# A change to a kernel

A Trainium2 kernel in raw Bass. Each change is traced through the code before it is run; then its result is given, and at the end why.

## The inputs

From the reference program:

~~~python
kernel_name = 'mk_gnn_resnorm_d4_gnn_r8_2f9f11'
~~~

The reference program's inputs, by name, type and shape:

~~~text
x: float32 [12500, 128]
src: int32 [200000]
dst: int32 [200000]
edge_attr_64: float32 [200000, 64]
edge_type_3: int32 [200000]
edge_weight: float32 [200000]
L0_gnn_bn1_gamma: float32 [128]
L0_gnn_bn1_beta: float32 [128]
L0_gnn_bn1_mean: float32 [128]
L0_gnn_bn1_var: float32 [128]
L0_gnn_W1: float32 [128, 128]
L0_gnn_b1: float32 [128]
L0_gnn_bn2_gamma: float32 [256]
L0_gnn_bn2_beta: float32 [256]
L0_gnn_bn2_mean: float32 [256]
L0_gnn_bn2_var: float32 [256]
L0_gnn_W2: float32 [256, 128]
L0_gnn_b2: float32 [128]
L1_gnn_We1: float32 [64, 128]
L1_gnn_be1: float32 [128]
L1_gnn_We2: float32 [128, 128]
L1_gnn_be2: float32 [128]
L1_gnn_Wt: float32 [1, 128]
L1_gnn_bt: float32 [128]
L1_gnn_Wn1: float32 [256, 128]
L1_gnn_bn1: float32 [128]
L1_gnn_Wn2: float32 [128, 128]
L1_gnn_bn2: float32 [128]
L2_gnn_W1: float32 [128, 128]
L2_gnn_b1: float32 [128]
L2_gnn_W2: float32 [128, 128]
L2_gnn_b2: float32 [128]
L3_gnn_Wq: float32 [128, 128]
L3_gnn_Wk: float32 [128, 128]
L3_gnn_Wv: float32 [128, 128]
L3_gnn_attn_lin: float32 [1, 4, 64]
L3_gnn_edge_embed_table: float32 [3, 128]
L3_gnn_Wout: float32 [128, 128]
L3_gnn_bout: float32 [128]
~~~

## The kernel

This version passes the check below. Parts that the changes do not touch are left out, as marked.

~~~python
import concourse.bass as bass
from concourse import mybir
from contextlib import ExitStack
F32, I32, BF16 = mybir.dt.float32, mybir.dt.int32, mybir.dt.bfloat16
ALU = mybir.AluOpType
ACT = mybir.ActivationFunctionType
AX = mybir.AxisListType
N, F, E = 12500, 128, 200000
H, HD, KINDS, EC = 4, 32, 3, 64
NP, NW, WB = 125, 100, 10
NPAIR = NW // (2 * WB)
TE = 128
FULL, REM = E // TE, E % TE
HB = 16
NPASS = -(-(FULL + 1) // (2 * HB))
NT = NPASS * 2 * HB
NCH = -(-(FULL + 1) // TE)
CHT, CHR = FULL // TE, FULL % TE
BP, BC = 112, NT // 112
PAD_DST, NO_KEY = 16000.0, 30000.0
ZERO_ROW = (TE - 1) * NT + NT - 1
SW = TE + 4
PAD_PLACE = 30000.0
BN_EPS, LN_EPS, DEN_EPS, MAX_FLOOR, FAR = 1e-3, 1e-5, 1e-10, -100.0, 2.0 ** 100
SLOPE = 0.2
RW = F + 2 * H
TW = F + H + KINDS * H
NACC = 99 * 128
AW = F + 4
NACCS = 4
CLEARS = 9
STOP_AFTER = None
class Count:
    def __init__(self, sem):
        self.sem, self.base = sem, 0
    def at(self, n):
        return self.base + n
    def close(self, n):
        self.base += n
class Chain:
    def __init__(self, eng, count, per=0, i=0):
        self.eng, self.count, self.offset, self.n = eng, count, per * i if per else 0, 0
    def link(self, instruction):
        self.n += 1
        instruction.then_inc(self.count.sem, 1)
        self.eng.wait_ge(self.count.sem, self.count.base + self.n + self.offset)
def gnn_kernel(nc, a, out):
    ctx = ExitStack()
    with ctx:
        build(nc, a, out, ctx)
def build(nc, a, out, ctx):
    def sb(name, shape, dt=F32, at=ctx):
        return at.enter_context(nc.sbuf_tensor(name, shape, dt))
    def dram(name, shape):
        return nc.dram_tensor(name, shape, F32, kind="Internal").ap()
    def count(name):
        return Count(ctx.enter_context(nc.semaphore(name)))
    x_state = [dram(f"x_state{n}", [N, F]) for n in range(2)]
    table = [dram(f"table{n}", [N, F]) for n in range(2)]
    table3 = dram("table3", [N, TW])
    runs = dram("runs", [TE * NT, F])
    runs3 = dram("runs3", [TE * NT, RW])
    keys = dram("keys", [NCH * TE, 2 * TE])
    starts_d = dram("starts_d", [NCH * TE, SW])
    src_rows = nc.dram_tensor("src_rows", [1, NT * TE], I32, kind="Internal").ap()
    primed = dram("primed", [8, 1])
    edge_before = dram("edge_before", [NP + 1, 1])
    by_run = dram("by_run", [NACC, F])
    acc = [dram(f"acc{k}", [NACC, AW]) for k in range(NACCS)]
    kd_edge = dram("kd_edge", [NCH * TE * TE + NP * TE, H])
    kd_rows = dram("kd_rows", [N, H])
    ident = sb("ident", [128, 128])
    iota_run = sb("iota_run", [128, 128])
    ones = sb("ones", [128, 128])
    kd_node = sb("kd_node", [NP, NW, H])
    zeros = sb("zeros", [128, 128])
    eps_ln = sb("eps_ln", [128, 1])
    src_T = sb("src_T", [128, NT + 2 * HB], I32)
    rank_T = sb("rank_T", [128, NT])
    carries = sb("carries", [128, NT])
    through = sb("through", [128, NT])
    last_row = sb("last_row", [BP, BC], I32)
    node_row = sb("node_row", [NP, NW + 2 * WB], I32)
    degree = sb("degree", [NP, NW])
    inv_count = sb("inv_count", [NP, NW])
    dinv = sb("dinv", [NP, NW])
    first_edge = sb("first_edge", [NP, NW])
    place = sb("place", [NP, NW + 2 * WB], I32)
    tile_place = sb("tile_place", [1, NT + 2 * HB], I32)
    idx_buf = sb("idx_buf", [128, 2, HB], I32)
    rank_buf = sb("rank_buf", [128, 2, HB])
    row_buf = sb("row_buf", [NP, 2, WB], I32)
    ps = ctx.enter_context(nc.psum_tensor("ps", [128, 8 * 512], F32))
    def bank(n, k=1):
        return ps[:, n * 512:(n + k) * 512]
    loaded = [count(f"loaded{s}") for s in range(2)]
    stored = [count(f"stored{s}") for s in range(2)]
    tab_stored = [count(f"tab_stored{s}") for s in range(2)]
    gathered = [count(f"gathered{s}") for s in range(4)]
    idx_ready = [count(f"idx_ready{s}") for s in range(4)]
    onehot_ready = [count(f"onehot_ready{s}") for s in range(2)]
    sums_ready = [count(f"sums_ready{s}") for s in range(2)]
    evacuated = [count(f"evacuated{s}") for s in range(2)]
    scattered = [count(f"scattered{k}") for k in range(NACCS)]
    window_in = [count(f"window_in{s}") for s in range(2)]
    counts_ready, counts_out, scatter_idx = count("counts_ready"), count("counts_out"), count("scatter_idx")
    dve_chain, act_chain, pool_chain = count("dve_chain"), count("act_chain"), count("pool_chain")
    half_searched = count("half_searched")
    stage_chains = count("update_chain"), count("norm_chain")
    pause = count("pause")
    setup_dma = count("setup_dma")
    names = ("agg_scaled x_turned x_turned_out agg_turned agg_turned_out product product_out residual "
             "variance deviation normed normed_turned normed_turned_out table_product table_out "
             "ea_turned ea_out gate_ready gate_out hid_ready hid_out ef_ready ef_out z_ready z_out msg_out "
             "pe_setup act_setup dve_setup pool_setup batch_done activated exponent exponent_out").split()
    c = {n: count(n) for n in names}
    every = [half_searched, *stage_chains, counts_ready, counts_out, scatter_idx, *idx_ready, *onehot_ready, *sums_ready, *evacuated, *c.values()]
    mat = {}
    with_cols = {}
    def weight(name, shape, src, pieces=None):
        t = sb("w_" + name, shape)
        mat[name] = t
        loads.append((t, src))
        return t
    loads = []
    for n in ("bn1_gamma", "bn1_beta", "bn1_mean", "bn1_var"):
        weight(n, [F, 1], a["L0_gnn_" + n].rearrange("(p o) -> p o", o=1))
    for n in ("bn2_gamma", "bn2_beta", "bn2_mean", "bn2_var"):
        weight(n, [F, 2], a["L0_gnn_" + n].rearrange("(o p) -> p o", o=2))
    for n, key in (("be1", "L1_gnn_be1"), ("be2", "L1_gnn_be2"), ("bt", "L1_gnn_bt"), ("gcn_b1", "L2_gnn_b1")):
        weight(n, [F, 1], a[key].rearrange("(p o) -> p o", o=1))
    for n, key in (("b1_rows", "L0_gnn_b1"), ("b2_rows", "L0_gnn_b2"), ("nb1_rows", "L1_gnn_bn1"),
                   ("nb2_rows", "L1_gnn_bn2"), ("gcn_b2_rows", "L2_gnn_b2"), ("bout_rows", "L3_gnn_bout")):
        weight(n, [128, F], a[key].partition_broadcast(128))
    weight("W1", [F, F], a["L0_gnn_W1"])
    weight("W2", [F, 2, F], a["L0_gnn_W2"].rearrange("(k p) n -> p k n", k=2))
    weight("We1", [EC, F], a["L1_gnn_We1"])
    weight("We2", [F, F], a["L1_gnn_We2"])
    weight("Wt", [1, F], a["L1_gnn_Wt"])
    weight("Wn1", [F, 2, F], a["L1_gnn_Wn1"].rearrange("(k p) n -> p k n", k=2))
    weight("Wn2", [F, F], a["L1_gnn_Wn2"])
    weight("gcn_W1", [F, F], a["L2_gnn_W1"])
    weight("gcn_W2", [F, F], a["L2_gnn_W2"])
    weight("Wq", [F, F], a["L3_gnn_Wq"])
    weight("Wk", [F, F], a["L3_gnn_Wk"])
    weight("Wv", [F, F], a["L3_gnn_Wv"])
    weight("Wout", [F, F], a["L3_gnn_Wout"])
    weight("a_q", [128, H, HD], a["L3_gnn_attn_lin"][0, :, 0:HD].partition_broadcast(128))
    weight("a_k", [128, H, HD], a["L3_gnn_attn_lin"][0, :, HD:2 * HD].partition_broadcast(128))
    weight("embed", [128, KINDS, F], a["L3_gnn_edge_embed_table"].partition_broadcast(128))
    bn1_scale, bn1_shift = sb("bn1_scale", [F, 1]), sb("bn1_shift", [F, 1])
    bn2_scale, bn2_shift = sb("bn2_scale", [F, 2]), sb("bn2_shift", [F, 2])
    score_w = sb("score_w", [F, (2 + KINDS) * H])
    score_tmp = sb("score_tmp", [F, F])
    m = mat
    setup = ExitStack()
    edge_i = sb("edge_i", [128, 3, NCH, TE], I32, at=setup)
    edge_f = sb("edge_f", [128, 3, NCH, TE], at=setup)
    with nc.Block() as block:
        @block.gpsimd
        def _(pool):
            ch = Chain(pool, pool_chain)
            nc.gpsimd.memset(zeros[:, :], 0.0)
            nc.gpsimd.memset(ones[:, :], 1.0)
            nc.gpsimd.memset(src_T[:, NT:NT + 2 * HB], 0)
            nc.gpsimd.memset(eps_ln[:, :], LN_EPS)
            ch.link(nc.gpsimd.memset(ident[:, :], 0.0))
            nc.gpsimd.affine_select(out=ident[:, :], in_=ident[:, :], compare_op=ALU.not_equal, fill=1.0, base=0,
                                    pattern=[[-1, 128]], channel_multiplier=1)
            nc.gpsimd.iota(iota_run[:, :], pattern=[[1, 128]], base=0, channel_multiplier=0,
                           allow_small_or_imprecise_dtypes=True)
            pool_chain.close(ch.n)
            for k in every:
                pool.sem_inc(k.sem, 1)
                k.close(1)
        @block.vector
        def _(dve):
            nc.vector.memset(edge_i[:, 0, CHT:NCH, :], int(PAD_DST))
            nc.vector.memset(edge_i[:, 1:3, CHT:NCH, :], 0)
        @block.sync
        def _(sp):
            for t, s in loads:
                full = t[:, :] if len(t.shape) == 2 else t[:, :, :]
                sp.dma_start(full, s, allow_slow_non_contiguous=True).then_inc(setup_dma.sem, 16)
# ... lines 185 to 190 stand in the diff
            for k, key in enumerate(("dst", "src", "edge_type_3")):
                v = a[key]
                whole, rest = CHT * TE * TE, CHR * TE
                sp.dma_start(edge_i[:, k, 0:CHT, :], v[0:whole].rearrange("(c p e) -> p c e", c=CHT, p=128)
                             ).then_inc(setup_dma.sem, 16)
                sp.dma_start(edge_i[0:CHR, k, CHT, :], v[whole:whole + rest].rearrange("(p e) -> p e", e=TE)
                             ).then_inc(setup_dma.sem, 16)
                sp.dma_start(edge_i[CHR:CHR + 1, k, CHT, 0:REM], v[FULL * TE:E].rearrange("(p e) -> p e", p=1)
                             ).then_inc(setup_dma.sem, 16)
                n += 3
            setup_dma.close(16 * n)
            sp.wait_ge(setup_dma.sem, setup_dma.at(0))
        @block.scalar
        def _(act):
            act.wait_ge(c["dve_setup"].sem, c["dve_setup"].at(2))
            nc.scalar.activation(bn1_scale[:, :], bn1_shift[:, :], ACT.Sqrt)
            nc.scalar.activation(bn2_scale[:, :], bn2_shift[:, :], ACT.Sqrt).then_inc(c["act_setup"].sem, 1)
        @block.vector
        def _(dve):
            ch = Chain(dve, dve_chain)
            nc.vector.tensor_scalar_add(bn1_shift[:, :], m["bn1_var"][:, :], BN_EPS).then_inc(c["dve_setup"].sem, 1)
            nc.vector.tensor_scalar_add(bn2_shift[:, :], m["bn2_var"][:, :], BN_EPS).then_inc(c["dve_setup"].sem, 1)
            c["dve_setup"].close(2)
            cols = [("Wq", m["a_q"][:, :, :])] + [("Wq", m["embed"][:, k, :].rearrange("p (h d) -> p h d", h=H))
                                                 for k in range(KINDS)] + [("Wk", m["a_k"][:, :, :])]
            tmp = score_tmp[:, :].rearrange("p (h d) -> p h d", h=H)
            for k, (w, row) in enumerate(cols):
                ch.link(nc.vector.tensor_tensor(tmp, m[w][:, :].rearrange("p (h d) -> p h d", h=H), row, ALU.mult))
                ch.link(nc.vector.tensor_reduce(score_w[:, k * H:(k + 1) * H], tmp, AX.X, ALU.add))
            dve.wait_ge(c["act_setup"].sem, c["act_setup"].at(1))
            c["act_setup"].close(1)
            for scale, shift, g, b, mean in ((bn1_scale, bn1_shift, "bn1_gamma", "bn1_beta", "bn1_mean"),
                                             (bn2_scale, bn2_shift, "bn2_gamma", "bn2_beta", "bn2_mean")):
                ch.link(nc.vector.reciprocal(scale[:, :], scale[:, :]))
                ch.link(nc.vector.tensor_tensor(scale[:, :], scale[:, :], m[g][:, :], ALU.mult))
                ch.link(nc.vector.tensor_tensor(shift[:, :], scale[:, :], m[mean][:, :], ALU.mult))
                ch.link(nc.vector.tensor_tensor(shift[:, :], m[b][:, :], shift[:, :], ALU.subtract))
            dve_chain.close(ch.n)
    work = ExitStack()
    start = sb("start", [128, NCH, TE], at=work)
    ranks = sb("ranks", [128, NCH, TE], at=work)
    valid = sb("valid", [128, NCH, TE], at=work)
    key_out = sb("key_out", [128, NCH, 2 * TE], at=work)
    dst_T = sb("dst_T", [128, NT], at=work)
    marks = sb("marks", [128, NCH, SW], at=work)
    with nc.Block() as block:
        @block.vector
        def _(dve):
            ch = Chain(dve, dve_chain)
            dst = edge_f[:, 0, :, :]
            ch.link(nc.vector.tensor_copy(edge_f[:, :, :, :], edge_i[:, :, :, :]))
            nc.vector.memset(start[:, :, 0:1], 1.0)
            ch.link(nc.vector.tensor_tensor(start[:, :, 1:TE], dst[:, :, 1:TE], dst[:, :, 0:TE - 1], ALU.not_equal))
            ch.link(nc.vector.tensor_scalar(valid[:, :, :], dst, float(N), None, ALU.is_lt))
            for k in range(NCH):
                last = nc.vector.tensor_tensor_scan(ranks[:, k, :], start[:, k, :], zeros[:, :], 0.0, ALU.add, ALU.add)
            ch.link(last)
            ch.link(nc.vector.tensor_tensor(ranks[:, :, :], ranks[:, :, :], valid[:, :, :], ALU.mult))
            nc.vector.tensor_scalar_add(ranks[:, :, :], ranks[:, :, :], -1.0).then_inc(c["dve_setup"].sem, 1)
            ch.link(nc.vector.scalar_tensor_tensor(key_out[:, :, 0:TE], dst, -NO_KEY, start[:, :, :], ALU.add, ALU.mult))
            ch.link(nc.vector.tensor_scalar_add(key_out[:, :, 0:TE], key_out[:, :, 0:TE], NO_KEY))
            ch.link(nc.vector.memset(marks[:, :, :], 0.0))
            nc.vector.tensor_scalar(marks[:, :, 0:TE], start[:, :, :], -FAR, None, ALU.mult)
            ch.link(nc.vector.memset(marks[:, :, TE:TE + 1], -FAR))
            nc.vector.tensor_copy(key_out[:, :, TE:2 * TE], dst).then_inc(c["dve_setup"].sem, 1)
            for k in range(NCH):
                wide = min(TE, NT - k * TE)
                for j, dest in enumerate((dst_T, src_T, rank_T)):
                    n = 3 * k + j
                    dve.wait_ge(c["pe_setup"].sem, c["pe_setup"].at(n + 1))
                    nc.vector.tensor_copy(dest[:, k * TE:k * TE + wide], bank(n % 8)[:, 0:wide]
                                          ).then_inc(c["x_turned_out"].sem, 1)
            dve_chain.close(ch.n)
        @block.tensor
        def _(pe):
            pe.wait_ge(c["dve_setup"].sem, c["dve_setup"].at(1))
            for k in range(NCH):
                for j, s in enumerate((edge_f[:, 0, k, :], edge_f[:, 1, k, :], ranks[:, k, :])):
                    n = 3 * k + j
                    if n >= 8:
                        pe.wait_ge(c["x_turned_out"].sem, c["x_turned_out"].at(n - 7))
                    nc.tensor.transpose(bank(n % 8)[:, 0:128], s, ident[:, :]).then_inc(c["pe_setup"].sem, 1)
        @block.sync
        def _(sp):
            sp.dma_start(src_rows[0, 0:NT * TE - NT * TE % (TE * TE)].rearrange("(c p e) -> p c e", p=128, e=TE),
                         edge_i[:, 1, 0:NT // TE, :]).then_inc(setup_dma.sem, 16)
            rest = NT % TE
            sp.dma_start(src_rows[0, (NT - rest) * TE:NT * TE].rearrange("(p e) -> p e", e=TE),
                         edge_i[0:rest, 1, NT // TE, :]).then_inc(setup_dma.sem, 16)
            setup_dma.close(32)
            sp.wait_ge(c["dve_setup"].sem, c["dve_setup"].at(2))
            sp.dma_start(keys.rearrange("(c p) k -> p c k", p=128), key_out[:, :, :]).then_inc(setup_dma.sem, 16)
            sp.dma_start(starts_d.rearrange("(c p) k -> p c k", p=128), marks[:, :, :]).then_inc(setup_dma.sem, 16)
            setup_dma.close(32)
            sp.wait_ge(setup_dma.sem, setup_dma.at(0))
    c["dve_setup"].close(2)
    c["pe_setup"].close(3 * NCH)
    c["x_turned_out"].close(3 * NCH)
    pick = sb("pick", [128, 2, 128], at=work)
    first_bc = sb("first_bc", [128, NT], at=work)
    last_bc = sb("last_bc", [128, NT], at=work)
    node_id = sb("node_id", [NP, NW], at=work)
    tiles_at = sb("tiles_at", [NP, NW], at=work)
    tile_f = sb("tile_f", [NP, NW], at=work)
    node_half = sb("node_half", [NP, NW], at=work)
    junk = sb("junk", [128, NT], at=work)
    row_f = sb("row_f", [BP, BC], at=work)
    single = sb("single", [128, NT], at=work)
    rank_bc = sb("rank_bc", [128, NT], at=work)
    place_f = sb("place_f", [1, NT], at=work)
    zero_row = sb("zero_row", [1, NT], at=work)
    blank = valid[:, :, :].rearrange("p c e -> p (c e)")[:, 0:NACC // 128 // CLEARS * AW]
    WIDE = NT // 4
    with nc.Block() as block:
        @block.gpsimd
        def _(pool):
            ch = Chain(pool, pool_chain)
            nc.gpsimd.memset(zero_row[:, :], 0.0)
            ch.link(nc.gpsimd.memset(pick[:, :, :], 0.0))
            for k, p in enumerate((0, TE - 1)):
                ins = nc.gpsimd.affine_select(out=pick[:, k, :], in_=pick[:, k, :], compare_op=ALU.not_equal,
                                              fill=1.0, base=-p, pattern=[[0, 128]], channel_multiplier=1)
            ins.then_inc(c["pool_setup"].sem, 1)
            nc.gpsimd.iota(node_id[:, :], pattern=[[1, NW]], base=0, channel_multiplier=NW,
                           allow_small_or_imprecise_dtypes=True).then_inc(c["pool_setup"].sem, 1)
            nc.gpsimd.iota(row_f[:, :], pattern=[[BP, BC]], base=0, channel_multiplier=1,
                           allow_small_or_imprecise_dtypes=True).then_inc(c["pool_setup"].sem, 1)
# ... lines 318 to 328 stand in the diff
            wide = NACC // 128 // CLEARS
            sp.dma_start(by_run.rearrange("(p a b) f -> p a (b f)", p=128, a=CLEARS),
                         blank[:, 0:wide * F].unsqueeze(1).to_broadcast([128, CLEARS, wide * F])).then_inc(setup_dma.sem, 16)
            for k in range(NACCS):
                sp.dma_start(acc[k].rearrange("(p a b) f -> p a (b f)", p=128, a=CLEARS),
                             blank[:, :].unsqueeze(1).to_broadcast([128, CLEARS, wide * AW])).then_inc(loaded[0].sem, 16)
            setup_dma.close(16)
        @block.tensor
        def _(pe):
            pe.wait_ge(c["pool_setup"].sem, c["pool_setup"].at(1))
            for k in range(2):
                for q in range(4):
                    nc.tensor.matmul(bank(4 * k + q)[:, 0:WIDE], pick[:, k, :], dst_T[:, q * WIDE:(q + 1) * WIDE],
                                     start=True, stop=True).then_inc(c["pe_setup"].sem, 1)
            for q in range(4):
                pe.wait_ge(c["x_turned_out"].sem, c["x_turned_out"].at(q + 1))
                nc.tensor.matmul(bank(4 + q)[:, 0:WIDE], pick[:, 1, :], rank_T[:, q * WIDE:(q + 1) * WIDE],
                                 start=True, stop=True).then_inc(c["normed_turned"].sem, 1)
            pe.wait_ge(c["dve_setup"].sem, c["dve_setup"].at(1))
            for k in range(BC):
                last = nc.tensor.matmul(bank(0)[0:BP, k:k + 1], rank_T[:, k * BP:(k + 1) * BP], pick[:, 1, 0:1],
                                        start=True, stop=True)
            last.then_inc(c["pe_setup"].sem, 1)
        @block.vector
        def _(dve):
            ch = Chain(dve, dve_chain)
            for k, dest in enumerate((first_bc, last_bc)):
                for q in range(4):
                    dve.wait_ge(c["pe_setup"].sem, c["pe_setup"].at(4 * k + q + 1))
                    ins = nc.vector.tensor_copy(dest[:, q * WIDE:(q + 1) * WIDE], bank(4 * k + q)[:, 0:WIDE])
                    if k == 1 and q < 3:
                        ins.then_inc(c["x_turned_out"].sem, 1)
            ins.then_inc(c["dve_setup"].sem, 1)
            dve.wait_ge(c["dve_setup"].sem, c["dve_setup"].at(1))
            dve.sem_inc(c["x_turned_out"].sem, 1)
            for q in range(4):
                dve.wait_ge(c["normed_turned"].sem, c["normed_turned"].at(q + 1))
                ins = nc.vector.tensor_copy(rank_bc[:, q * WIDE:(q + 1) * WIDE], bank(4 + q)[:, 0:WIDE])
            ch.link(ins)
            dve.wait_ge(c["dve_setup"].sem, c["dve_setup"].at(1))
            nc.vector.memset(carries[:, 0:1], 0.0)
            nc.vector.tensor_tensor(carries[:, 1:NT], first_bc[:, 1:NT], last_bc[:, 0:NT - 1], ALU.is_equal)
            ch.link(nc.vector.tensor_scalar(junk[:, :], first_bc[:, :], float(N), None, ALU.is_lt))
            ch.link(nc.vector.tensor_tensor(carries[:, :], carries[:, :], junk[:, :], ALU.mult))
            nc.vector.memset(through[:, 0:1], 0.0)
            ch.link(nc.vector.tensor_tensor(single[:, :], first_bc[:, :], last_bc[:, :], ALU.is_equal))
            ch.link(nc.vector.tensor_tensor(through[:, 1:NT], carries[:, 1:NT], single[:, 0:NT - 1], ALU.mult))
            row = rank_bc[0:1, :]
            ch.link(nc.vector.scalar_tensor_tensor(row, row, 1.0, carries[0:1, :], ALU.add, ALU.subtract))
            nc.vector.memset(place_f[0:1, 0:1], 0.0)
            ch.link(nc.vector.tensor_tensor_scan(place_f[0:1, 1:NT], row[:, 0:NT - 1], zero_row[0:1, 0:NT - 1], 0.0,
                                                 ALU.add, ALU.add))
            ch.link(nc.vector.tensor_tensor(place_f[0:1, :], place_f[0:1, :], carries[0:1, :], ALU.subtract))
            ch.link(nc.vector.tensor_scalar(place_f[0:1, :], place_f[0:1, :], 0.0, float(N), ALU.max, ALU.min))
            nc.vector.tensor_copy(tile_place[:, 0:NT], place_f[0:1, :])
            nc.vector.memset(tile_place[:, NT:NT + 2 * HB], 0)
            dve.wait_ge(c["pe_setup"].sem, c["pe_setup"].at(9))
            dve.wait_ge(c["pool_setup"].sem, c["pool_setup"].at(3))
            ch.link(nc.vector.tensor_scalar(junk[0:BP, 0:BC], bank(0)[0:BP, 0:BC], 0.0, float(NT), ALU.max, ALU.mult))
            ch.link(nc.vector.tensor_tensor(row_f[:, :], row_f[:, :], junk[0:BP, 0:BC], ALU.add))
            nc.vector.tensor_copy(last_row[:, :], row_f[:, :])
            nc.vector.tensor_scalar_add(node_half[:, :], node_id[:, :], 0.5)
            dve_chain.close(ch.n)
    c["pool_setup"].close(4)
    c["pe_setup"].close(9)
    c["dve_setup"].close(1)
    c["x_turned_out"].close(4)
    c["normed_turned"].close(4)
    found = sb("found", [NP, 2, WB, 2 * TE], at=work)
    found_junk = sb("found_junk", [NP, 3, TE], at=work)
    tally = sb("tally", [NP, 3, NW], at=work)
    edge_end = sb("edge_end", [NP, NW], at=work)
    tmp_n = sb("tmp_n", [NP, NW], at=work)
    held = sb("held", [NP, 1], at=work)
    before = sb("before", [NP, NP], at=work)
    tile_buf = sb("tile_buf", [NP, 2, WB], I32, at=work)
    with nc.Block() as block:
        @block.gpsimd
        def _(pool):
            ch = Chain(pool, pool_chain)
# ... lines 409 to 420 left out
        def _(act):
            with act.Fori(0, NPAIR) as i:
                for s in range(2):
                    for j in range(WB // 2, WB):
                        w = bass.ds((2 * i + s) * WB + j, 1)
                        ins = nc.scalar.activation(bank(4, 4)[0:NP, 0:NT], first_bc[0:NP, :], ACT.Sign, bias=node_half[:, w],
                                                   scale=-1.0, accum_out=tiles_at[:, w]).then_inc(act_chain.sem, 1)
                        act.wait_ge(act_chain.sem, act_chain.at((2 * i + s) * (WB // 2) + j - WB // 2 + 1))
                    act.sem_inc(half_searched.sem, 1)
        @block.vector
        def _(dve):
# ... lines 432 to 481 left out
            ch.link(nc.vector.tensor_tensor_scan(tmp_n[:, :], tally[:, 1, :], zeros[0:NP, 0:NW], 0.0, ALU.add, ALU.add))
# ... lines 483 to 502 left out
        def _(pe):
            pe.wait_ge(c["pool_setup"].sem, c["pool_setup"].at(1))
            pe.wait_ge(c["x_turned_out"].sem, c["x_turned_out"].at(1))
            nc.tensor.matmul(bank(0)[0:NP, 0:1], before[:, :], held[:, :], start=True, stop=True
                             ).then_inc(c["x_turned"].sem, 1)
        @block.sync
        def _(sp):
            sp.dma_start(edge_before[0:1, :], zeros[0:1, 0:1]).then_inc(setup_dma.sem, 16)
            for n, k in enumerate((*stored, *tab_stored)):
                sp.dma_start(primed[n:n + 1, :], zeros[0:1, 0:1]).then_inc(k.sem, 16)
# ... lines 513 to 521 left out
            sp.wait_ge(loaded[0].sem, loaded[0].at(16 * NACCS))
    loaded[0].close(16 * NACCS)
    with nc.Block() as block:
        @block.scalar
        def _(act):
            nc.scalar.activation(dinv[:, :], dinv[:, :], ACT.Sqrt)
# ... lines 528 to 543 left out
    def node_phase(kind, x_in, x_out, tab_in, tab_out, pre_only=False):
# ... lines 545 to 563 left out
        parts = sb(kind + "_parts", [NP, 2, NACCS, WB, AW], at=buf) if kind == "L0" else None
# ... lines 565 to 568 left out
        n_loads = 16 * (has_x + has_own + NACCS * (kind == "L0"))
# ... lines 570 to 572 left out
        with nc.Block() as block:
            @block.sync
            def _(sp):
                def load(i, s):
                    if has_x:
                        sp.dma_start(xb[:, s, :, :], nodes(x_in)[:, window(i, s), :]).then_inc(loaded[s].sem, 16)
                    if kind == "L0":
                        for k in range(NACCS):
# ... lines 581 to 622 left out
                def _(pool):
                    with pool.Fori(0, NPAIR) as i:
                        for s in range(2):
                            pool.wait_ge(idx_ready[s].sem, idx_ready[s].at(i + 1))
                            pool.sem_inc(pause.sem, 1)
                            for j in range(WB):
                                nc.gpsimd.indirect_dma_start(
                                    agg[:, s, j, :], None, run_rows,
                                    bass.IndirectOffsetOnAxis(ap=row_buf[:, s, j:j + 1], axis=0)
                                ).then_inc(gathered[s].sem, 16)
# ... lines 633 to 869 left out
    def node_layer(kind, x_in, x_out, tab_in, tab_out):
# ... lines 871 to 885 left out
        parts = sb(kind + "_parts", [NP, 2, NACCS, WB, AW], at=buf) if kind == "L0" else None
# ... lines 887 to 906 left out
        with nc.Block() as block:
            @block.sync
            def _(sp):
# ... lines 910 to 913 left out
                def load_parts(i, s):
                    for k in range(NACCS):
# ... lines 916 to 946 left out
                def _(pool):
                    with pool.Fori(0, NPAIR) as i:
                        for s in range(2):
                            pool.wait_ge(idx_ready[s].sem, idx_ready[s].at(i + 1))
                            pool.sem_inc(pause.sem, 1)
                            for j in range(WB):
                                nc.gpsimd.indirect_dma_start(
                                    agg[:, s, j, :], None, run_rows,
                                    bass.IndirectOffsetOnAxis(ap=row_buf[:, s, j:j + 1], axis=0)
                                ).then_inc(gathered[s].sem, 16)
# ... lines 957 to 1046 left out
            def _(dve):
# ... lines 1048 to 1050 left out
                def update(i, s):
# ... lines 1052 to 1057 left out
                    else:
                        dve.wait_ge(window_in[s].sem, window_in[s].at(16 * NACCS * (i + 1)))
# ... lines 1060 to 1169 left out
        for s in range(2):
# ... lines 1171 to 1173 left out
            else:
                window_in[s].close(16 * NACCS * NPAIR)
# ... lines 1176 to 1197 left out
            def _(pool):
                with pool.Fori(0, NPASS) as i:
                    for s in range(2):
                        pool.wait_ge(idx_ready[s].sem, idx_ready[s].at(i + 1))
                        pool.sem_inc(pause.sem, 1)
                        for t in range(HB):
                            nc.gpsimd.indirect_dma_start(got[:, s, t, :], None, tab_in, bass.IndirectOffsetOnAxis(
                                ap=idx_buf[:, s, t:t + 1], axis=0)).then_inc(gathered[s].sem, 16)
# ... lines 1206 to 1232 left out
            def _(act):
                with act.Fori(0, NPASS) as i:
                    for s in range(2):
                        act.wait_ge(stored[s].sem, stored[s].at(16 * i))
                        for q in range(4):
                            act.wait_ge(sums_ready[s].sem, sums_ready[s].at(4 * i + q + 1))
                            nc.scalar.activation(sums[:, s, 4 * q:4 * q + 4, :].rearrange("p t f -> p (t f)"),
                                                 bank(4 * s + q), ACT.Copy).then_inc(evacuated[s].sem, 1)
            @block.sync
            def _(sp):
                with sp.Fori(0, NPASS) as i:
                    for s in range(2):
                        sp.wait_ge(evacuated[s].sem, evacuated[s].at(4 * (i + 1)))
                        sp.dma_start(run_view[:, halves(i, s), :], sums[:, s, :, :]).then_inc(stored[s].sem, 16)
                for s in range(2):
                    sp.wait_ge(stored[s].sem, stored[s].at(16 * NPASS))
# ... lines 1249 to 1257 left out
    def scatter_pass():
# ... lines 1259 to 1262 left out
        same = sb("same", [TE, 2, HB, TE], BF16, at=buf)
# ... lines 1264 to 1273 left out
            def _(pool):
                ch = Chain(pool, pool_chain)
                nc.gpsimd.iota(spare_base[:, :], pattern=[[0, 1]], base=N, channel_multiplier=1,
                               allow_small_or_imprecise_dtypes=True)
                ch.link(nc.gpsimd.memset(tri[:, :], 1.0))
                nc.gpsimd.affine_select(out=tri[:, :], in_=tri[:, :], compare_op=ALU.is_gt, fill=0.0, base=0,
                                        pattern=[[1, TE]], channel_multiplier=-1)
                nc.gpsimd.memset(ones_b[:, :], 1.0)
                nc.gpsimd.memset(rows_in[:, :, :, F:AW], 1.0)
                pool_chain.close(ch.n)
# ... lines 1284 to 1291 left out
        with nc.Block() as block:
            @block.sync
            def _(sp):
                with sp.Fori(0, NPASS) as i:
                    for s in range(2):
                        sp.wait_ge(sums_ready[s].sem, sums_ready[s].at(HB * i))
                        sp.sem_inc(pause.sem, 1)
                        source_load(sp, i, s)
                        tile_loads(sp, 0, i, s)
            @block.vector
            def _(dve):
                PER = 6
                with dve.Fori(0, NPASS) as i:
                    for s in range(2):
# ... lines 1306 to 1328 left out
                        for k in range(NACCS):
                            dve.wait_ge(scattered[k].sem, scattered[k].at(16 * (HB // NACCS) * (n - 1)))
# ... lines 1331 to 1366 left out
            def _(act):
                for s in range(2):
                    tile_loads(act, 1, 0, s)
                with act.Fori(0, NPASS) as i:
                    for s in range(2):
# ... lines 1372 to 1376 left out
                        for k in range(NACCS):
                            act.wait_ge(scattered[k].sem, scattered[k].at(16 * (HB // NACCS) * (n - 1)))
# ... lines 1379 to 1394 left out
            def _(pool):
                with pool.Fori(0, NPASS) as i:
                    for s in range(2):
                        pool.wait_ge(idx_ready[s].sem, idx_ready[s].at(i + 1))
                        for t in range(HB):
                            k = t % NACCS
                            if t % 2 == 0:
                                pool.wait_ge(evacuated[0].sem, evacuated[0].at((2 * i + s) * 8 + t // 2 + 1))
                            pool.wait_ge(scattered[k].sem, scattered[k].at(16 * ((2 * i + s) * (HB // NACCS) + t // NACCS)))
                            pool.sem_inc(pause.sem, 1)
                            nc.gpsimd.indirect_dma_start(acc[k], bass.IndirectOffsetOnAxis(ap=idx_buf[:, s, t:t + 1], axis=0),
                                                         to_add[:, s, t, :], None, compute_op=ALU.add
                                                         ).then_inc(scattered[k].sem, 16)
                for k in range(NACCS):
                    pool.wait_ge(scattered[k].sem, scattered[k].at(16 * (HB // NACCS) * 2 * NPASS))
        for k in scattered:
            k.close(16 * (HB // NACCS) * 2 * NPASS)
# ... lines 1412 to 1433 left out
            def _(pool):
                for k in range(BC):
                    nc.gpsimd.indirect_dma_start(lasts[:, k, :], None, runs, bass.IndirectOffsetOnAxis(
                        ap=last_row[:, k:k + 1], axis=0)).then_inc(gathered[0].sem, 16)
            @block.sync
            def _(sp):
                sp.dma_start(firsts[:, :, :], first_rows).then_inc(loaded[0].sem, 16)
                sp.wait_ge(c["residual"].sem, c["residual"].at(1))
                sp.dma_start(first_rows, firsts[:, :, :]).then_inc(stored[0].sem, 16)
                sp.wait_ge(stored[0].sem, stored[0].at(16))
            @block.tensor
            def _(pe):
                pe.wait_ge(gathered[0].sem, gathered[0].at(16 * BC))
                for k in range(BC):
                    ins = nc.tensor.transpose(bank(k // 4)[:, (k % 4) * BP:(k % 4 + 1) * BP], lasts[:, k, :], ident[0:BP, 0:BP])
                ins.then_inc(c["x_turned"].sem, 1)
                pe.wait_ge(c["normed"].sem, c["normed"].at(1))
                for k in range(BC):
                    ins = nc.tensor.transpose(bank(4 + k // 4)[0:BP, (k % 4) * F:(k % 4 + 1) * F],
                                              carried[:, k * BP:(k + 1) * BP], ident[:, :])
                ins.then_inc(c["normed_turned"].sem, 1)
# ... lines 1455 to 1495 left out
            def _(dve):
                nc.vector.memset(time_f[:, CHT:NCH, :], 0.0)
# ... lines 1498 to 1515 left out
            def _(dve):
                ch = Chain(dve, dve_chain)
                dve.wait_ge(loaded[0].sem, loaded[0].at(48))
                ch.link(nc.vector.tensor_copy(wt_f[:, :], m["Wt"][:, :]))
                for full, part in ((time_f[:, :, :], lambda k: time_b[:, k, :, :]), (wt_f[:, :], lambda k: wt_b[:, k, :])):
                    for k in range(3):
                        ch.link(nc.vector.tensor_copy(part(k), full))
                        if k < 2:
                            ch.link(nc.vector.tensor_tensor(full, full, part(k), ALU.subtract))
                nc.vector.memset(wt_f[:, :], 0.0).then_inc(c["dve_setup"].sem, 1)
                dve_chain.close(ch.n)
# ... lines 1527 to 1561 left out
            def _(pool):
                with pool.Fori(0, NPASS) as i:
                    for v in range(4):
                        pool.wait_ge(idx_ready[v].sem, idx_ready[v].at(i + 1))
                        pool.sem_inc(pause.sem, 1)
                        for t in range(UT):
                            nc.gpsimd.indirect_dma_start(got[:, v, t, :], None, tab_in, bass.IndirectOffsetOnAxis(
                                ap=idx4[:, v, t:t + 1], axis=0)).then_inc(gathered[v].sem, 16)
# ... lines 1570 to 1764 left out
            def _(pool):
                nc.gpsimd.memset(blank[:, :], 0.0).then_inc(c["pool_setup"].sem, 1)
                nc.gpsimd.iota(spare[:, :], pattern=[[1, NW]], base=NCH * TE * TE, channel_multiplier=NW,
                               allow_small_or_imprecise_dtypes=True).then_inc(c["pool_setup"].sem, 1)
# ... lines 1769 to 1836 left out
            def _(sp):
                sp.dma_start(natural[:, :, :, :], kd_edge[0:NCH * TE * TE, :].rearrange("(c p e) h -> p c e h", p=128, e=TE)
                             ).then_inc(loaded[0].sem, 16)
# ... lines 1840 to 1861 left out
            def _(pe):
                for k in range(NCH):
                    s = k % 2
                    pe.wait_ge(c["normed"].sem, c["normed"].at(k + 1))
                    wait(pe, c["x_turned_out"], k - 1)
                    for h in range(H):
                        nc.tensor.transpose(bank(2 * s)[:, h * TE:(h + 1) * TE], held_kd[:, s, h, :], ident[:, :])
                    nc.tensor.transpose(bank(2 * s + 1)[:, 0:TE], type_f[:, k, :], ident[:, :]).then_inc(c["x_turned"].sem, 1)
# ... lines 1870 to 1893 left out
            def _(pool):
                with pool.Fori(0, NPASS) as i:
                    for s in range(2):
                        pool.wait_ge(idx_ready[s].sem, idx_ready[s].at(i + 1))
                        pool.sem_inc(pause.sem, 1)
                        for t in range(HB):
                            nc.gpsimd.indirect_dma_start(got[:, s, t, :], None, table3, bass.IndirectOffsetOnAxis(
                                ap=idx_buf[:, s, t:t + 1], axis=0)).then_inc(gathered[s].sem, 16)
# ... lines 1902 to 2061 left out
            def _(sp):
                sp.dma_start(firsts[:, :, :], first_rows).then_inc(loaded[0].sem, 16)
                sp.wait_ge(loaded[0].sem, loaded[0].at(16))
# ... lines 2065 to 2069 left out
                def _(pe):
                    for first_bank, wide, f0, _ in pieces:
                        for k in range(BC):
                            ins = nc.tensor.transpose(bank(first_bank + k // 4)[0:wide, (k % 4) * BP:(k % 4 + 1) * BP],
                                                      lasts[:, k, f0:f0 + wide], ident[0:BP, 0:BP])
                        ins.then_inc(c["x_turned"].sem, 1)
                @block.vector
                def _(dve):
                    for n, (first_bank, wide, f0, dest) in enumerate(pieces):
                        dve.wait_ge(c["x_turned"].sem, c["x_turned"].at(n + 1))
                        nc.vector.memset(dest[:, 0:1], 0.0)
                        for k in range(4):
                            w = min(4 * BP, NT - k * 4 * BP)
                            nc.vector.tensor_copy(dest[:, 1 + k * 4 * BP:1 + k * 4 * BP + w], bank(first_bank + k)[0:wide, 0:w])
# ... lines 2084 to 2116 left out
            def _(act):
                act.wait_ge(c["exponent"].sem, c["exponent"].at(1))
                nc.scalar.activation(alpha[:, :], alpha[:, :], ACT.Exp)
                nc.scalar.activation(beta[:, :], beta[:, :], ACT.Exp).then_inc(c["exponent_out"].sem, 1)
            @block.tensor
            def _(pe):
                pe.wait_ge(c["normed"].sem, c["normed"].at(1))
                for k, s_ in enumerate((alpha, beta)):
                    for q in range(4):
                        nc.tensor.matmul(bank(4 * k + q)[:, 0:WIDE], head_of[:, :], s_[:, q * WIDE:(q + 1) * WIDE],
                                         start=True, stop=True).then_inc(c["product"].sem, 1)
# ... lines 2128 to 2131 left out
            def _(pe):
                for k in range(BC):
                    nc.tensor.transpose(bank(k // 4)[0:BP, (k % 4) * F:(k % 4 + 1) * F], carried[:, k * BP:(k + 1) * BP], ident[:, :])
                    nc.tensor.transpose(bank(4)[0:BP, k * H:(k + 1) * H], carried_d[:, k * BP:(k + 1) * BP], ident[0:H, 0:H])
                    ins = nc.tensor.transpose(bank(5)[0:BP, k * H:(k + 1) * H], carried_m[:, 1 + k * BP:1 + (k + 1) * BP], ident[0:H, 0:H])
                ins.then_inc(c["x_turned"].sem, 1)
# ... lines 2138 to 2162 left out
            def _(act):
                act.wait_ge(c["exponent"].sem, c["exponent"].at(1))
                nc.scalar.activation(own_f[:, :, :], own_f[:, :, :], ACT.Exp)
                nc.scalar.activation(carry_f[:, :, :], carry_f[:, :, :], ACT.Exp).then_inc(c["exponent_out"].sem, 1)
            @block.sync
            def _(sp):
                sp.wait_ge(c["residual"].sem, c["residual"].at(1))
                sp.dma_start(first_rows, firsts[:, :, :]).then_inc(stored[0].sem, 16)
                sp.wait_ge(stored[0].sem, stored[0].at(16))
# ... lines 2172 to 2178 left out
            def _(sp):
                sp.dma_start(nodes(out), nodes(x_dram)).then_inc(setup_dma.sem, 16)
                setup_dma.close(16)
                sp.wait_ge(setup_dma.sem, setup_dma.at(0))
# ... lines 2183 to 2219 left out
    return run(nc, [arrays], core_ids=[0]).results[0]["out"]
~~~

## The check

Each version is built for the chip and then run in the instruction-level simulator with its race detector on. The run must end, and the outputs must be finite and agree with the reference within bounds. A version can fail by a data race, a semaphore race, a deadlock, NaN or inf, wrong values, a read of memory that it has not written, or a refusal by the build. The simulator fills memory that was never written with NaN and refuses most reads of bytes that still belong to an earlier tile. The race detector takes semaphore waits and drains, with what follows from them, as order. Queue order serves between TensorE's matmuls and transposes, except in the row-tile case below; on another engine it does not order a compute instruction's write after an earlier compute instruction's read, whatever the distance. It also counts as data races, when nothing orders them, two engines on one PSUM bank and 32-partition quadrant, reads included; two matmuls from different row tiles of one tiling mode into one bank and quadrant; and two Pool instructions in which different Q7 cores both read or both write the same 16 partitions, the cores being counted from each operand's start partition. A wait on an engine's compute instruction covers its earlier compute instructions. Most reads of SBUF or PSUM bytes last written under another tensor's name are refused, padding included.

## Change 1, to the kernel above

~~~diff
--- before.py
+++ after.py
@@ -185,6 +185,14 @@
             setup_dma.close(16 * len(loads))
             sp.wait_ge(setup_dma.sem, setup_dma.at(0))
     with nc.Block() as block:
+        @block.gpsimd
+        def _(pool):
+            for _ in range(HB // NACCS + 1):
+                for k in range(NACCS):
+                    pool.dma_start(primed[4 + k:5 + k, :], zeros[0:1, 0:1]).then_inc(scattered[k].sem, 16)
+            for k in scattered:
+                k.close(16 * (HB // NACCS + 1))
+                pool.wait_ge(k.sem, k.at(0))
         @block.sync
         def _(sp):
             n = 0
@@ -318,11 +326,6 @@
             ch.link(nc.gpsimd.memset(blank[:, :], 0.0))
             pool.sem_inc(c["pool_setup"].sem, 1)
             pool_chain.close(ch.n)
-            for _ in range(HB // NACCS + 1):
-                for k in range(NACCS):
-                    pool.dma_start(primed[4 + k:5 + k, :], zero_row[0:1, 0:1]).then_inc(scattered[k].sem, 16)
-                    pool.wait_ge(scattered[k].sem, scattered[k].at(16))
-                    scattered[k].close(16)
         @block.sync
         def _(sp):
             sp.wait_ge(c["pool_setup"].sem, c["pool_setup"].at(4))
~~~

### Trace

1. The diff, hunk by hunk.
- Hunk 1 adds a GpSimd stream to the second block: 20 DMAs from `zeros[0:1, 0:1]` into the DRAM rows `primed[4 + k:5 + k, :]`, each adding 16 to `scattered[k]`, then one `close` and one wait per semaphore.
- Hunk 2 removes the same 20 DMAs from the fourth block. There the source was `zero_row[0:1, 0:1]`, and every DMA was followed by `pool.wait_ge(scattered[k].sem, scattered[k].at(16))` and `close(16)`.

2. Loop bounds. `HB // NACCS + 1` = 16 // 4 + 1 = 5 rounds, with k = 0..3. Rows 4, 5, 6, 7 are written, and `primed` is `[8, 1]`, so all are in bounds. Each row receives 5 writes of the same 4 bytes.

3. Is the new source written before it is read? `nc.gpsimd.memset(zeros[:, :], 0.0)` is the first Pool instruction of the first block. It is followed in that stream by `ch.link(nc.gpsimd.memset(ident[:, :], 0.0))`, which increments `pool_chain` and makes Pool wait on it. A wait on an engine's compute instruction covers its earlier compute instructions, so the memset of `zeros` is complete before Pool reaches the new DMAs. `zeros` is allocated on `ctx` and written under its own name. Nothing in the second block writes it.

4. Is the operand legal? Source and destination are both F32, shape `[1, 1]`, SBUF to DRAM, issued from GpSimd, with an increment of 16. The SBUF address is partition 0, offset 0 of the tensor, which is element aligned. No space is added.

5. Final semaphore bases. Old code: 5 times `close(16)` per k, giving base 80 and value 80. New code: `k.close(16 * (HB // NACCS + 1))` gives base 80, and `k.at(0)` = 80. Five DMAs at 16 each give 80, so each wait is met exactly by the full count and cannot hang. No printed line uses `scattered` between the second block and `scatter_pass`. There `scattered[k].at(16 * (HB // NACCS) * (n - 1))` with n = 0 gives 80 − 64 = 16, positive as before; the definition of `n` is left out. The Pool wait for i = 0, s = 0, t = 0 is `at(0)` = 80, unchanged.

6. Could different increments meet a wait? The new wait at 80 needs all five DMAs of that k, so no partial sum meets it. The later wait at 16 used to match a value at which exactly one DMA had been waited for. Now five DMAs share the semaphore in flight and 16 can be made of parts of several. That wait is reached only after Pool has waited for 80 and several blocks have passed, so every increment precedes it. How the detector treats a wait at 16 in that state is not settled by printed lines; at most it is a later semaphore complaint.

7. Waits removed with hunk 2. Old order for row 4: DMA in round 0, wait `scattered[0]` ≥ 16; DMA in round 1, wait ≥ 32; and so on to 80. Each write to row 4 had landed before the next was issued. The other removed effect, a read of `zero_row`, leaves `memset(zero_row)` and its Vector reader as they were. `pool.sem_inc(c["pool_setup"].sem, 1)` stands before the removed lines and is kept, so `close(4)` still matches.

8. The new stream by hand. Round 0: DMAs 1 to 4 write rows 4, 5, 6, 7. Round 1: DMA 5 writes row 4 again. Between DMA 1 and DMA 5 stand only three other `dma_start` calls, no wait and no drain. Round 2: DMA 9 writes row 4. Round 4: DMAs 17 to 20 write rows 4 to 7 for the fifth time. The first wait, `pool.wait_ge(k.sem, k.at(0))`, comes after DMA 20.

9. Does the shared queue order DMA 1 before DMA 5? The Trainium skill, page "DMA: Bandwidth & Descriptors", states that descriptors on one queue start in order but an earlier one need not have finished writing when a later one completes, that nothing orders DMAs across the 16 engines, and that the completion semaphore is the only order available. The check counts semaphore waits and drains as order, and the shared queue does not order these two writes for it. DMA 1 and DMA 5 are therefore two unordered writes to the same 4 DRAM bytes. Both write 0.0, so the contents are the same either way, but the detector looks at accesses, and this pair is present on every schedule.

10. Other writers of `primed`. `sp.dma_start(primed[n:n + 1, :], zeros[0:1, 0:1])` runs over `(*stored, *tab_stored)`, n = 0..3, rows disjoint from 4..7.

11. Weighing. The source is written, the operands are legal and the bases stay at 80, so a refusal, a hang or wrong values are not expected. The write-after-write on `primed[4:5, :]` between rounds 0 and 1 is certain and arises in the second block, ahead of the merely possible complaint of step 6 in `scatter_pass`. A report on several DMAs in flight on one semaphore is a lesser alternative. The forecast is a data race in DRAM.

Verdict before the run: it fails with a data race (chance of passing: 14 in 100).

### Result

The version failed with a data race.

~~~text
RaceCondition: Single-core race (core 0)
WRITE(primed) without proper synchronization with prior op WRITE(primed) that updates scattered0 to 16, but this WRITE only waited on scattered0 >= 0. Both are SDMA packets (numbered per (queue, engine) ring, over the whole run, in the order their producers registered them): prior is packets on SWDGE queue 0 (qPoolDynamic) engines 0,1,2,3,4,5,6,7,8,9,10,11,12,13,14,15 (#0 on engine 0); current is packets on SWDGE queue 0 (qPoolDynamic) engines 0,1,2,3,4,5,6,7,8,9,10,11,12,13,14,15 (#4 on engine 0): same ring (engine 0), but no packet from #0 up to (not including) #4 carries DMB or WB, and a bi [cut]
Prior Instruction I-170 :  PL DMACopy out=[dt.float32@primed_set+4:[[1, 1], [1, 1]]] in=[dt.float32@zeros_set:[[128, 1], [1, 1]]] queue=qPoolDynamic mode=Copy oob_is_err=True cce_op=AluOpType.bypass single_packet=False ant_dge_precooked=False  update:S[scattered0]+=16
Current Instruction I-174 :  PL DMACopy out=[dt.float32@primed_set+4:[[1, 1], [1, 1]]] in=[dt.float32@zeros_set:[[128, 1], [1, 1]]] queue=qPoolDynamic mode=Copy oob_is_err=True cce_op=AluOpType.bypass single_packet=False ant_dge_precooked=False  update:S[scattered0]+=16
~~~

## Trying a fix

Step 9 found it: I-170 and I-174, packets #0 and #4 (message cut after that), both write primed+4 and update scattered0, the latter having waited only for >= 0. The moved wait stands after all five rounds; each round needs its own before row reuse.

~~~diff
--- before.py
+++ after.py
@@ -191,7 +191,7 @@
                 for k in range(NACCS):
                     pool.dma_start(primed[4 + k:5 + k, :], zeros[0:1, 0:1]).then_inc(scattered[k].sem, 16)
-            for k in scattered:
-                k.close(16 * (HB // NACCS + 1))
-                pool.wait_ge(k.sem, k.at(0))
+                for k in scattered:
+                    k.close(16)
+                    pool.wait_ge(k.sem, k.at(0))
         @block.sync
         def _(sp):
~~~

Each round issues four DMAs to distinct rows and waits for all four full counts, 16 up to 80, before a row is written again. Only one DMA per semaphore is then in flight, so the later wait at 16 again matches a whole DMA. The bases still end at 80, the source was written and waited for in the first block, and no space is added. A fault in left-out lines is the small remaining risk. Chance of passing: 94 in 100.

The patched version passed the check.

The run confirms that waits of 16, 32 and so on to 80 between the rounds remove the race; the patched version was not run on a chip. It cures the fault. It gives up part of the overlap: four DMAs are in flight instead of 20, and row 4 also waits for rows 5 to 7. The forecast's wait at 16 rests on the left-out `n`.

## Why change 1 failed

The rule is in the Trainium skill, page "DMA: Bandwidth & Descriptors": an earlier DMA on the same queue need not have finished writing, and the queue is no substitute for a wait on its completion semaphore, which orders the next. Before the change, `pool.wait_ge(scattered[k].sem, scattered[k].at(16))` after every DMA gave that order.

Each write carries the same 0.0 and no printed line reads `primed`, so a chip would hold the same bytes in either order.

The trace in hindsight. The forecast was right, and steps 8 and 9 decided it. Steps 5 and 6 rested on the left-out definition of `n`, taking n = 0 for the wait at 80 − 64 = 16. The patched version keeps one DMA in flight per `scattered[k]`, so its pass does not settle the possible semaphore complaint of step 6 or the lesser alternative of step 11.

To carry over. When per-DMA waits are merged into one wait after a loop of DMAs, list the bytes that each DMA reads and writes, and check that no bytes written by one are read or written by a later one before that wait. A shared queue does not order an access after an earlier write, and equal data does not satisfy the race detector.
